# A change to a kernel

A Trainium2 kernel in Tile for eight cores. Each change is traced through the code before it is run; then its result is given, and at the end why.

## The inputs

From the reference program:

~~~python
kernel_name = 'mk_perceiver_d1_seqx_r2_f9faf3'
~~~

The reference program's inputs, by name, type and shape, before any split over the cores:

~~~text
x: bfloat16 [16, 64, 512]
ctx_1024: bfloat16 [16, 512, 512]
L0_xattn_Wq: bfloat16 [512, 1024]
L0_xattn_bq: bfloat16 [1024]
L0_xattn_Wk: bfloat16 [512, 1024]
L0_xattn_bk: bfloat16 [1024]
L0_xattn_Wv: bfloat16 [512, 1024]
L0_xattn_bv: bfloat16 [1024]
L0_xattn_Wo: bfloat16 [1024, 512]
L0_xattn_bo: bfloat16 [512]
L0_xattn_ln_gamma: bfloat16 [512]
L0_xattn_ln_beta: bfloat16 [512]
L0_attn_Wq: bfloat16 [512, 512]
L0_attn_bq: bfloat16 [512]
L0_attn_Wk: bfloat16 [512, 512]
L0_attn_bk: bfloat16 [512]
L0_attn_Wv: bfloat16 [512, 512]
L0_attn_bv: bfloat16 [512]
L0_attn_Wo: bfloat16 [512, 512]
L0_attn_bo: bfloat16 [512]
L0_ffn_W1: bfloat16 [8, 512, 2048]
L0_ffn_b1: bfloat16 [8, 2048]
L0_ffn_W2: bfloat16 [8, 2048, 512]
L0_ffn_b2: bfloat16 [8, 512]
L0_ffn_Wr: bfloat16 [512, 8]
L0_ffn_br: bfloat16 [8]
~~~

## The kernel

This version passes the check below. Parts that the changes do not touch are left out, as marked.

~~~python
import numpy as np
import concourse.bass as bass
import concourse.tile as tile
from concourse import mybir
from concourse.libnrt import (
    PhysicalAddress,
    get_dma_mask_from_physical,
    logical_to_physical_core_id,
)
BF = mybir.dt.bfloat16
F32 = mybir.dt.float32
I32 = mybir.dt.int32
# ... lines 13 to 25 left out
def _consts():
    import ml_dtypes
    ident = np.eye(128)
# ... lines 29 to 32 left out
    cb = np.concatenate([ident, tri, ones, iota, pair], axis=1).astype(ml_dtypes.bfloat16)
# ... lines 34 to 44 left out
    first = (np.arange(128) // 16 % 2 == 0).astype(float)
    half = np.stack([first * s, (1 - first) * s], axis=1)
    row = np.concatenate([128 * np.arange(1, 4), np.arange(1, 6)])
    cf = np.concatenate([rope, half, np.tile(row[None], (128, 1))], axis=1).astype(np.float32)
    return cb, cf
def _route(arm, targets):
    first = arm.logical - arm.logical % 8
# ... lines 52 to 68 left out
def kernel(tc, ins, outs):
# ... lines 70 to 72 left out
    cb_d = nc.inline_tensor(cb_np, name="cb_table")
# ... lines 74 to 78 left out
    with contextlib.ExitStack() as st:
        const = st.enter_context(tc.tile_pool(name="const", bufs=1))
        wpool = st.enter_context(tc.tile_pool(name="wpool", bufs=1))
        keep = st.enter_context(tc.tile_pool(name="keep", bufs=1))
        small = st.enter_context(tc.tile_pool(name="small", bufs=4))
# ... lines 84 to 86 left out
        wall = keep.tile([128, 4, 8], F32, name="wall")
        prt = keep.tile([128, 4, 512], BF, name="prt")
        fin = keep.tile([128, 8, 512], BF, name="fin")
        cb = const.tile([128, 514], BF, name="cb")
        cf = const.tile([128, 266], F32, name="cf")
        ident, tri, ones, iota = (cb[:, i * 128 : (i + 1) * 128] for i in range(4))
        pair2 = cb[:, 512:514]
        xin = keep.tile([128, 512], BF, name="xin")
# ... lines 95 to 108 left out
        cc = st.enter_context(
            tc.collective(replica_groups=groups, shared_outs=[xall[:], wall[:], prt[:], fin[:]], sems=6)
        )
        bpos = {}
        def bias_rows(eng, col, items):
            off = 0
            for nm, rows, ap in items:
                eng.dma_start(out=brow[off : off + rows, col, :], in_=ap)
                bpos[nm] = col * 128 + off
# ... lines 118 to 124 stand in the diff
            nc.scalar, 0,
            [(nm, 8, row_view(nm)) for nm in ("L0_xattn_bq", "L0_xattn_bk")],
        )
        nc.sync.dma_start(out=wk[:, :, 0:256], in_=wk_v[:, :, 0:256])
        nc.sync.dma_start(out=xin[:], in_=ins["x"].rearrange("b s d -> (b s) d"))
# ... lines 130 to 135 left out
        nc.sync.dma_start(out=cb[:, 128:514], in_=cb_d[:, 128:514])
# ... lines 137 to 141 left out
        aw = {}
        def load_aw(nm):
            t = wpool.tile([128, 4, 512], BF, name="a" + nm)
            nc.sync.dma_start(
                out=t[:], in_=ins["L0_attn_" + nm].rearrange("(k p) n -> p k n", p=128)
            )
            aw[nm] = t
        rowb = const.tile([128, 512], BF, name="rowb")
        nc.gpsimd.memset(rowb[:], 0.0)
        sel = const.tile([128, 4, 128], BF, name="sel")
        nc.gpsimd.memset(sel[:], 0.0)
        for i in range(4):
            nc.gpsimd.memset(sel[32 * i : 32 * i + 1, i, :], 1.0)
# ... lines 155 to 158 left out
        gb = const.tile([128, 2, 512], BF, name="gb")
# ... lines 160 to 182 left out
        b2_t = const.tile([8, 512], BF, name="b2_t")
        nc.sync.dma_start(out=b2_t[:], in_=ins["L0_ffn_b2"])
        wm = wpool.tile([128, 4, 8192], BF, name="wm")
# ... lines 186 to 194 left out
        def keep_warm(dst, n):
            for _ in range(n):
                nc.tensor.matmul(
                    dst, lhsT=zero[:, 0:128], rhs=zero[:], start=True, stop=True,
                    skip_group_check=True,
                )
        def ln_stats(chunks, between=None):
            stt = small.tile([128, 2, 6], F32, name="stt")
            for i, c in enumerate(chunks):
                nc.vector.bn_stats(out=stt[:, i, :], in_=c)
                if between is not None:
                    between(i)
            return ln_rstd(stt[:, 0 : len(chunks), :])
        def ln_rstd(stats):
            mv = small.tile([128, 2], F32, name="mv")
            nc.vector.bn_aggr(out=mv[:], in_=stats)
            lnv = small.tile([128, 1], F32, name="lnv")
            nc.scalar.activation(out=lnv[:], in_=mv[:, 1:2], func=ACT.Ln, bias=eps[:])
            rstd = small.tile([128, 1], F32, name="rstd")
            nc.scalar.activation(out=rstd[:], in_=lnv[:], func=ACT.Exp, scale=-0.5)
            return mv, rstd
        def normalize(dst, src, mv, rstd):
            nc.vector.tensor_scalar(
                out=dst, in0=src, scalar1=mv[:, 0:1], scalar2=rstd[:],
                op0=ALU.subtract, op1=ALU.mult,
            )
        x1 = keep.tile([128, 512], F32, name="x1")
        with (
            ph1,
            contextlib.ExitStack() as st1,
            tc.tile_pool(name="xa", bufs=1) as xa,
            tc.tile_pool(name="xw", bufs=3) as xw,
            tc.tile_pool(name="pp", bufs=3, space=bass.MemoryType.PSUM) as pp,
            tc.tile_pool(name="pt", bufs=3, space=bass.MemoryType.PSUM) as ptp,
            tc.tile_pool(name="ps", bufs=2, space=bass.MemoryType.PSUM) as psp,
        ):
            ctxT = xa.tile([128, 4, 1024], BF, name="ctxT")
            def ctx_transpose(r):
# ... lines 233 to 239 stand in the diff
            bt = const.tile([128, 256], F32, name="bt")
            bq8 = const.tile([128, 8], F32, name="bq8")
            xnT = xa.tile([128, 4, 128], BF, name="xnT")
            def bias_transpose(col):
                bt_ps = ptp.tile([128, 128], BF, name="bt_ps", tag="tr")
                nc.tensor.transpose(bt_ps[:], brow[:, col, :], ident)
                nc.vector.tensor_copy(out=bt[:, col * 128 : col * 128 + 128], in_=bt_ps[:])
            def x_transpose():
                tp = ptp.tile([128, 4, 128], BF, name="tp", tag="tr")
                for k in range(4):
                    nc.tensor.transpose(tp[:, k, :], xnb[:, k * 128 : (k + 1) * 128], ident)
                nc.vector.tensor_scalar_mul(out=xnT[:], in0=tp[:], scalar1=0.125)
            def q_proj(jj):
# ... lines 253 to 262 left out
                for h in range(2):
                    pr = slice(64 * h, 64 * h + 64)
                    nc.vector.tensor_tensor(
                        out=qbd[pr, jj * 4 : jj * 4 + 4, :, 64 * h : 64 * h + 64],
                        in0=qp[pr, :, :, :],
                        in1=bq8[pr, jj * 4 : jj * 4 + 4].unsqueeze(2).unsqueeze(3).to_broadcast([64, 4, 2, 64]),
                        op=ALU.add,
                    )
            PTs = {}
            pcT = xa.tile([128, 4, 8, 2, 2, 64], BF, name="pcT")
            kcs = {}
            Ps = {}
            def k_proj(i):
                b, j = divmod(i, 8)
                kp = pp.tile([128, 512], F32, name="kp", tag="big")
                for k in range(4):
                    nc.tensor.matmul(
                        kp[:],
                        lhsT=wk[:, k, j * 128 : (j + 1) * 128],
                        rhs=ctxT[:, k, b * 512 : (b + 1) * 512],
                        start=k == 0,
                        stop=k == 3,
                    )
                kc = xw.tile([128, 512], BF, name="kc", bufs=4)
                c0 = bpos["L0_xattn_bk"] + j
                nc.scalar.activation(
                    out=kc[:], in_=kp[:], func=ACT.Identity, bias=bt[:, c0 : c0 + 1]
                )
                kcs[i] = kc
            def scores(i):
                b, j = divmod(i, 8)
                sp = psp.tile([128, 512], F32, name="sp", tag="s")
                nc.tensor.matmul(sp[:], lhsT=qbd[:, j, b, :], rhs=kcs.pop(i)[:], start=True, stop=True)
                nmax = small.tile([128, 1], F32, name="nmax")
# ... lines 297 to 299 left out
                P = xw.tile([128, 512], BF, name="P")
                rs = small.tile([128, 1], F32, name="rs")
# ... lines 302 to 304 left out
                ri = small.tile([128, 1], F32, name="ri")
# ... lines 306 to 308 left out
            def p_transpose(i):
                b, j = divmod(i, 8)
                P = Ps.pop(i)
                pt = ptp.tile([128, 4, 128], BF, name="ptt", tag="tr")
                for kt in range(4):
                    nc.tensor.transpose(pt[:, kt, :], P[:, kt * 128 : (kt + 1) * 128], ident)
# ... lines 315 to 319 left out
            def p_ctx(b, hf, c):
# ... lines 321 to 329 left out
                (nc.vector.tensor_copy if c % 2 else nc.scalar.copy)(
                    out=pcT[:, c, 4 * hf : 4 * hf + 4, :, b, :],
                    in_=pc[:].rearrange("p (j h q) -> p j h q", j=4, h=2),
                )
            oT = xa.tile([128, 8, 128], BF, name="oT")
# ... lines 335 to 350 stand in the diff
                    in0=op_[:],
                    in1=bt[:, c0 + 4 * jj : c0 + 4 * jj + 4].unsqueeze(2).to_broadcast([128, 4, 128]),
                    op=ALU.add,
                )
# ... lines 355 to 362 stand in the diff
            xn = xa.tile([128, 512], F32, name="xn")
            nc.gpsimd.tensor_scalar(
# ... lines 365 to 383 stand in the diff
            nc.gpsimd.tensor_add(out=x1[:], in0=xin[:], in1=gb[:, 1, :])
            res = xn
            halves = (slice(0, 256), slice(256, 512))
            o_proj(1)
            yps = [pp.tile([128, 256], F32, name="yp", tag="big") for _ in halves]
            for jj in range(2):
                for yp, cs in zip(yps, halves):
                    if jj == 0:
                        nc.tensor.matmul(
                            yp[:], lhsT=sel[:, 0, :], rhs=rowb[:, cs], start=True, stop=False,
                        )
                    for j in range(4 * jj, 4 * jj + 4):
# ... lines 396 to 419 stand in the diff
        ordered = {mybir.EngineType.PE, mybir.EngineType.DVE, mybir.EngineType.Activation}
        def send_to_die(*parts):
            for arm in tc.SwitchCoreId([mybir.EngineType.Pool]):
                me = arm.logical % 8
                tg = [4 * (me // 4) + t for t in range(4)]
                for src, dst, sem in parts:
                    cc.remote_dma_fused(
                        [
# ... lines 428 to 432 left out
                            for t, (rid, pnc, m) in enumerate(_route(arm, tg))
                        ]
                    )
        with (
            tc.tile_pool(name="sa", bufs=1) as sa,
            tc.tile_pool(name="qps", bufs=3, space=bass.MemoryType.PSUM) as qps,
            tc.tile_pool(name="sps", bufs=1, space=bass.MemoryType.PSUM) as sps,
            tc.tile_pool(name="tps", bufs=1, space=bass.MemoryType.PSUM) as tps,
            tc.manual_schedule(engines=ordered),
        ):
            S = sps.tile([128, 4, 512], F32, name="S2")
            qr = sa.tile([128, 2, 2, 128], BF, name="qr")
            qm = sa.tile([128, 2, 2, 2, 128], BF, name="qm")
            k2 = sa.tile([128, 2, 2, 128], BF, name="k2")
            vbd = sa.tile([128, 2, 8, 66], BF, name="vbd")
            bvb = sa.tile([128, 4, 128], BF, name="bvb")
            c0 = bpos["L0_attn_bv"]
            nc.gpsimd.tensor_copy(
                out=bvb[:], in_=bt[:, c0 : c0 + 4].unsqueeze(2).to_broadcast([128, 4, 128])
            )
            nc.gpsimd.memset(vbd[:], 0.0)
            nc.gpsimd.tensor_copy(
# ... lines 455 to 460 stand in the diff
            nc.gpsimd.tensor_copy(out=wr32[:], in_=wr[:])
            nc.gpsimd.tensor_sub(
                out=db1[:], in0=bt[:, cb1 + 16 : cb1 + 32], in1=bt[:, cb1 : cb1 + 16]
            )
            nc.gpsimd.memset(kk[:, 0:1], 0.0)
            nc.gpsimd.memset(kk[:, 1:2], 1.0)
            mv, rstd = ln_stats([x1[:]])
            xnb = sa.tile([128, 512], BF, name="xnb2")
            normalize(xnb[:], x1[:], mv, rstd)
            rc_ps = qps.tile([128, 2, 8], F32, name="rc_ps", tag="q")
# ... lines 471 to 473 left out
            keep_warm(S[:, 0, :], 8)
            rc = sa.tile([128, 2, 8], F32, name="rc")
            nc.scalar.mul(out=rc[:, 0, :], in_=rc_ps[:, 0, :], mul=-1.0)
            nc.scalar.copy(out=rc[:, 1, :], in_=rc_ps[:, 1, :])
            xnT = sa.tile([128, 4, 192], BF, name="xnT2")
            tp = tps.tile([128, 4, 128], BF, name="tp2", tag="t")
            for k in range(4):
                nc.tensor.transpose(tp[:, k, :], xnb[:, k * 128 : (k + 1) * 128], ident)
            nc.vector.tensor_copy(out=xnT[:, :, 0:128], in_=tp[:])
            nc.scalar.copy(out=xnT[:, :, 128:192], in_=tp[:, :, 0:64])
            qk = {}
            for i, nm in ((2, "Wq"), (3, "Wk")):
                ps = qps.tile([128, 2, 2, 128], F32, name="qk_ps", tag="q")
                for par in range(2):
                    for jj in range(2):
                        cols = bass.ds(256 * jj + par, 128, 2)
                        nc.tensor.matmul(
                            ps[:, par, jj, :], lhsT=rowb[:, cols], rhs=sel[:, i, :], start=True, stop=False
                        )
                        for k in range(4):
                            nc.tensor.matmul(
                                ps[:, par, jj, :],
                                lhsT=aw[nm][:, k, cols],
                                rhs=xnT[:, k, 0:128],
# ... lines 498 to 510 stand in the diff
                        op=ALU.mult,
                    )
                if nm == "Wk":
                    nc.vector.tensor_scalar_mul(
                        out=qm[:, 0, :, :, :], in0=qr[:], scalar1=cf[:, 256:257]
                    )
                dst = qr if nm == "Wq" else k2
                for par in range(2):
                    nc.vector.tensor_add(
                        out=dst[:, par, :, :].rearrange("p j t -> p (j t)"),
# ... lines 521 to 527 stand in the diff
                for k in range(4):
                    nc.tensor.matmul(
                        vp[:],
                        lhsT=xnT[:, k, 64 * sw : 64 * sw + 128],
                        rhs=aw["Wv"][:, k, :],
# ... lines 533 to 536 left out
                for h in range(2):
                    pr = slice(64 * h, 64 * h + 64)
                    nc.scalar.copy(
                        out=vbd[pr, (h + sw) % 2, :, 32 * h : 32 * h + 32], in_=vv[pr, :, h, :]
                    )
            for hs in range(2):
                for jj in range(2):
                    for par in range(2):
                        for b in range(2):
                            bs = slice(64 * b, 64 * b + 64)
                            for r in range(4):
                                pr = slice(32 * r, 32 * r + 32)
                                c0 = (2 * jj + hs) * 64
                                nc.tensor.matmul(
                                    S[bs, r, c0 : c0 + 64],
                                    lhsT=qm[pr, hs, par, jj, bs],
                                    rhs=k2[pr, par, jj, bs],
                                    start=par == 0,
# ... lines 555 to 561 stand in the diff
            ET = sa.tile([128, 8, 128], BF, name="ET")
            zr = sa.tile([128, 8, 2], F32, name="zr")
            On = sa.tile([128, 8, 2, 32], BF, name="On")
            cT = sa.tile([128, 4, 128], BF, name="cT")
            for jj in range(2):
                Sj = S[:, :, 128 * jj : 128 * jj + 128].rearrange("p r (h n) -> p r h n", h=2)
                nc.vector.tensor_reduce(out=mx[:, jj, :, :], in_=Sj, axis=AX.X, op=ALU.max)
                nc.vector.tensor_tensor(
# ... lines 570 to 572 left out
                    op=ALU.subtract,
# ... lines 574 to 579 left out
            tp8 = tps.tile([128, 8, 128], BF, name="tp3", tag="t")
            ops = {}
            def e_transpose(jj):
                tp = tp8[:, 4 * jj : 4 * jj + 4, :]
                for r in range(4):
                    nc.tensor.transpose(tp[:, r, :], E[:, 4 * jj + r, :], ident)
                (nc.scalar.copy if jj else nc.vector.tensor_copy)(
                    out=ET[:, 4 * jj : 4 * jj + 4, :], in_=tp
                )
            def av(jj):
                ops = qps.tile([128, 4, 66], F32, name="ops", tag="q")
                for r in range(4):
                    for b in range(2):
                        bs = slice(64 * b, 64 * b + 64)
                        nc.tensor.matmul(
                            ops[bs, r, :], lhsT=ET[:, 4 * jj + r, bs], rhs=vbd[:, b, 4 * jj + r, :],
                            start=True, stop=True,
                        )
                rs4 = slice(4 * jj, 4 * jj + 4)
                nc.vector.reciprocal(out=zr[:, rs4, :], in_=ops[:, :, 64:66])
                nc.vector.tensor_tensor(
                    out=On[:, rs4, :, :].rearrange("p r h d -> p (r h) d"),
                    in0=ops[:, :, 0:64].rearrange("p r (h d) -> p r h d", h=2),
                    in1=zr[:, rs4, :].unsqueeze(3).to_broadcast([128, 4, 2, 32]),
                    op=ALU.mult,
                )
            def o_transpose(jj):
                tp = tps.tile([128, 2, 128], BF, name="tpo", tag="t")
                for i in range(2):
                    nc.tensor.transpose(
                        tp[:, i, :],
                        On[:, 4 * jj + 2 * i : 4 * jj + 2 * i + 2, :, :].rearrange("p r h d -> p (r h d)"),
                        ident,
                    )
# ... lines 614 to 665 stand in the diff
                out=lg[:], in0=lt[:], scalar=rstd[:], in1=rc[:, 1, :], op0=ALU.mult, op1=ALU.add
            )
            nm = small.tile([128, 1], F32, name="nm")
            nc.vector.tensor_reduce(out=nm[:], in_=lg[:], axis=AX.X, op=ALU.max, negate=True)
            ex = small.tile([128, 8], F32, name="ex")
            nc.scalar.activation(out=ex[:], in_=lg[:], func=ACT.Exp, bias=nm[:])
            nc.scalar.preload_act_table_set("gelu_and_others")
            t8 = small.tile([128, 8], F32, name="t8")
            nc.vector.max(out=t8[:], in_=lg[:])
            we = small.tile([128, 8], F32, name="we")
            wsum = small.tile([128, 1], F32, name="wsum")
            nc.vector.scalar_tensor_tensor(
                out=we[:], in0=lg[:], scalar=t8[:, 1:2], in1=ex[:],
                op0=ALU.is_ge, op1=ALU.mult, accum_out=wsum[:],
            )
            wrc = small.tile([128, 1], F32, name="wrc")
# ... lines 682 to 695 stand in the diff
        with (
            tc.tile_pool(name="fm", bufs=1) as fm,
            tc.tile_pool(name="fw", bufs=3) as fw,
            tc.tile_pool(name="acc", bufs=1, space=bass.MemoryType.PSUM) as accp,
            tc.tile_pool(name="gp", bufs=1, space=bass.MemoryType.PSUM) as gp,
# ... lines 701 to 711 stand in the diff
            pp_ = gp.tile([128, 5, 2], F32, name="pp_", tag="g")
            nc.tensor.matmul(pp_[:], lhsT=tri, rhs=m[:, 4:9, :], start=True, stop=False)
            for d in range(1, 5):
                nc.tensor.matmul(
                    pp_[:], lhsT=ones, rhs=m[:, 4 - d : 9 - d, :], start=False, stop=d == 4
                )
            mb = fm.tile([128, 4, 2], F32, name="mb")
            nc.vector.tensor_scalar(
                out=mb[:], in0=m[:, 4:8, :], scalar1=-BIG, scalar2=BIG, op0=ALU.mult, op1=ALU.add
            )
            posb = fm.tile([128, 2, 4], BF, name="posb")
            nc.vector.tensor_tensor(
                out=posb[:].rearrange("p e s -> p s e"), in0=pp_[:, 0:4, :], in1=mb[:], op=ALU.add
            )
            cnt = fm.tile([128, 2], F32, name="cnt")
            acc = [accp.tile([128, 512], F32, name=f"acc{s}") for s in range(4)]
            def one_hot(posk, wk):
                P = fw.tile([128, 4, 128], BF, name="Pg")
                Pw = fw.tile([128, 4, 128], BF, name="Pw")
# ... lines 731 to 738 left out
                nc.gpsimd.tensor_tensor(
                    out=Pw[:], in0=P[:], in1=wk.unsqueeze(2).to_broadcast(shp), op=ALU.mult,
                )
                return P, Pw
            def gather(P, Pw):
                xsel = fw.tile([128, 4, 128], BF, name="xsel")
                g = [
                    gp.tile([128, 2, 128], F32, name="gx", tag="g"),
                    hpp.tile([128, 2, 128], F32, name="gx2", tag="hp_"),
                ]
                for s2 in range(2):
                    for d2 in range(2):
                        for s in (2 * s2, 2 * s2 + 1):
                            for i in range(2):
                                dt = 2 * d2 + i
                                nc.tensor.matmul(
                                    g[d2][:, i, :], lhsT=xall[:, s, dt * 128 : (dt + 1) * 128],
                                    rhs=P[:, s, :], start=s == 0 and i == 0, stop=s == 3,
                                    skip_group_check=True,
                                )
                nc.vector.tensor_copy(out=xsel[:, 0:2, :], in_=g[0][:])
                nc.scalar.copy(out=xsel[:, 2:4, :], in_=g[1][:])
                ct_ps = gp.tile([128, 4, 128], BF, name="ct_ps", tag="g")
                for s in range(4):
                    nc.tensor.transpose(ct_ps[:, s, :], Pw[:, s, :], ident)
# ... lines 764 to 770 stand in the diff
                    hp_ = hpp.tile([128, 4, 128], F32, name="hp_", tag="hp_")
                    for i in range(4):
                        ht = 4 * h4 + i
                        for k in range(4):
                            nc.tensor.matmul(
                                hp_[:, i, :], lhsT=w1f(k, ht), rhs=xsel[:, k, :],
                                start=k == 0, stop=k == 3,
                            )
# ... lines 779 to 792 stand in the diff
                        skip_group_check=True,
                    )
            def own_expert(e):
# ... lines 796 to 802 stand in the diff
            hcnt = fm.tile([128, 2], F32, name="hcnt")
            dpos = fm.tile([128, 4], F32, name="dpos")
            dw = fm.tile([128, 4], F32, name="dw")
            it2 = fm.tile([128, 5], F32, name="it2")
            nit = fm.tile([128, 2], F32, name="nit")
            nii = fm.tile([128, 1], I32, name="nii")
            def overflow_setup():
                nc.vector.tensor_tensor(
                    out=ov[:],
                    in0=cnt[:].unsqueeze(2).to_broadcast([128, 2, 3]),
                    in1=cf[:, 258:261].unsqueeze(1).to_broadcast([128, 2, 3]),
                    op=ALU.is_gt,
                )
                nc.vector.tensor_reduce(out=hcnt[:], in_=ov[:], axis=AX.X, op=ALU.add)
                nc.vector.tensor_sub(out=dpos[:], in0=pos[:, 1, :], in1=pos[:, 0, :])
                nc.vector.tensor_sub(out=dw[:], in0=wown[:, :, 1], in1=wown[:, :, 0])
            def overflow_count():
                nc.vector.tensor_add(out=nit[:, 0:1], in0=hcnt[:, 0:1], in1=hcnt[:, 1:2])
                nc.vector.tensor_scalar(
                    out=it2[:], in0=cf[:, 261:266], scalar1=nit[:, 0:1], scalar2=None, op0=ALU.is_lt
                )
                nc.vector.tensor_reduce(out=nit[:, 1:2], in_=it2[:], axis=AX.X, op=ALU.add)
                nc.vector.tensor_copy(out=nii[:], in_=nit[:, 1:2])
            def piece_params(kt):
                ek = fw.tile([128, 1], F32, name="ek")
# ... lines 828 to 830 left out
                eki = fw.tile([128, 1], I32, name="eki")
                nc.vector.tensor_copy(out=eki[:], in_=ek[:])
                er = nc.values_load(
                    eki[0:1, 0:1], engines=[mybir.EngineType.PE], min_val=0, max_val=1,
                    skip_runtime_bounds_check_because="the result of a comparison",
                )
                noff = fw.tile([128, 1], F32, name="noff")
                nc.vector.scalar_tensor_tensor(
                    out=noff[:], in0=ek[:], scalar=hcnt[:, 0:1], in1=kt, op0=ALU.mult, op1=ALU.subtract
                )
                nc.vector.tensor_scalar(
                    out=noff[:], in0=noff[:], scalar1=128.0, scalar2=-128.0, op0=ALU.mult, op1=ALU.add
                )
                posf = fw.tile([128, 4], F32, name="posf")
                posk = fw.tile([128, 4], BF, name="posk")
                wk_ = fw.tile([128, 4], F32, name="wk_")
                nc.vector.scalar_tensor_tensor(
                    out=posf[:], in0=dpos[:], scalar=ek[:], in1=pos[:, 0, :], op0=ALU.mult, op1=ALU.add
                )
                nc.vector.tensor_scalar_add(out=posk[:], in0=posf[:], scalar1=noff[:])
                nc.vector.scalar_tensor_tensor(
                    out=wk_[:], in0=dw[:], scalar=ek[:], in1=wown[:, :, 0], op0=ALU.mult, op1=ALU.add
                )
                P, Pw = one_hot(posk[:], wk_[:])
                b1k = fw.tile([128, 16], F32, name="b1k")
                nc.vector.scalar_tensor_tensor(
                    out=b1k[:], in0=db1[:], scalar=ek[:], in1=bt[:, cb1 : cb1 + 16],
                    op0=ALU.mult, op1=ALU.add,
                )
                def w(which, a, b):
# ... lines 861 to 867 stand in the diff
            g0 = gather(*one_hot(posb[:, 0, :], wown[:, :, 0]))
            pos = fm.tile([128, 2, 4], F32, name="pos")
            nc.vector.tensor_tensor(
                out=pos[:].rearrange("p e s -> p s e"), in0=pp_[:, 0:4, :], in1=mb[:], op=ALU.add
# ... lines 872 to 875 left out
            P, Pw, ex2 = piece_params(kk[:, 0:1])
            overflow_count()
            nit_v = nc.values_load(
                nii[0:1, 0:1], min_val=0, max_val=5,
# ... lines 880 to 888 stand in the diff
                ffn(*g3, ex3, False)
                nc.vector.tensor_scalar_add(out=kk[:, 1:2], in0=kk[:, 1:2], scalar1=1.0)
            for cs in halves:
                for s in range(4):
                    (nc.vector.tensor_copy if s % 2 else nc.scalar.copy)(
                        out=ps_[:, s, cs], in_=acc[s][:, cs]
                    )
        send_to_die(
            (lambda t: ps_[:, t, halves[0]], lambda q: prt[:, q, halves[0]], 2),
            (lambda t: ps_[:, t, halves[1]], lambda q: prt[:, q, halves[1]], 3),
        )
        fo = late.tile([128, 512], BF, name="fo")
# ... lines 901 to 914 stand in the diff
                    first = arm.logical - me
                    ph = logical_to_physical_core_id(first, arm.node_id_4 & 1, trn_type="TRN2")
                    pa = PhysicalAddress.from_phys(ph)
                    full = get_dma_mask_from_physical(arm.pa.phys, ph)
                    mk = sum(1 << e for e in [e for e in range(16) if full >> e & 1][:8])
                    cc.remote_dma_fused(
                        [
                            bass.RemoteDMATransfer(
                                dma_engine_mask=mk,
                                srcs=[fo[:, cs]],
                                dsts=[
                                    bass.Dst(
                                        fin[:, me, cs], rid=pa.rid, pnc=pa.pnc,
# ... lines 928 to 933 left out
                    if me == 0:
                        cc.wait_inc(cc.sems[4 + i], 64, acquire=[fin[:, :, cs]])
                        store.dma_start(
                            out=out.rearrange("(r b) s d -> (b s) r d", b=2)[:, :, cs],
                            in_=fin[:, :, cs],
                        )
~~~

## The check

Each version is built for the chip and then run in the instruction-level simulator with its race detector on. The run must end, and the outputs must be finite and agree with the reference within bounds. A version can fail by a data race, a semaphore race, a deadlock, NaN or inf, wrong values, a read of memory that it has not written, or a refusal by the build. The simulator fills memory that was never written with NaN and refuses most reads of bytes that still belong to an earlier tile. Tile gives a tile its slot at its first write; tiles of one tag take their slots in the order in which the code first writes them, while other ready work may be reordered; a deadlock over slots is found when the kernel is built.

## Change 1, to the kernel above

~~~diff
--- before.py
+++ after.py
@@ -118,7 +118,8 @@
                 off += rows
         def row_view(nm):
             return ins[nm].rearrange("(r f) -> r f", f=128)
-        nc.sync.dma_start(out=cb[:, 0:128], in_=cb_d[:, 0:128])
+        base = nc.vector.snap((nc.vector.partition_id() % 4) * 2, min_val=0, max_val=6)
+        nc.scalar.dma_start(out=cb[:, 0:128], in_=cb_d[:, 0:128])
         nc.sync.dma_start(out=ctxn[:, 0:2, :], in_=ctx_v[:, 0:2, :])
         nc.scalar.dma_start(out=ctxn[:, 2:4, :], in_=ctx_v[:, 2:4, :])
         bias_rows(
@@ -233,7 +234,7 @@
                 tp = ptp.tile([128, 4, 128], BF, name="tp", tag="tr")
                 for k in range(4):
                     nc.tensor.transpose(tp[:, k, :], ctxn[:, r, k * 128 : (k + 1) * 128], ident)
-                copy = (nc.vector.tensor_copy, nc.scalar.copy)[r % 2]
+                copy = nc.scalar.copy if r in (2, 5, 7) else nc.vector.tensor_copy
                 copy(out=ctxT[:, :, r * 128 : (r + 1) * 128], in_=tp[:])
             st1.enter_context(tc.manual_schedule(engines={mybir.EngineType.PE}))
             keep_warm(pp.tile([128, 512], F32, name="warm_ps", tag="big")[:], 6)
@@ -335,16 +336,17 @@
             def o_proj(jj):
                 c0 = bpos["L0_xattn_bv"]
                 op_ = pp.tile([128, 4, 128], F32, name="op_", tag="big")
-                for j in range(4):
-                    for c in range(4):
+                for c in range(4):
+                    for j in range(4):
                         for h in range(2):
                             n0 = (4 * jj + j) * 128 + 64 * h
                             nc.tensor.matmul(
                                 op_[64 * h : 64 * h + 64, j, :],
                                 lhsT=wv[:, c, n0 : n0 + 64],
                                 rhs=pcT[:, c, 4 * jj + j, h, :, :],
-                                start=c == 0,
+                                start=c == 0 and j == 0,
                                 stop=c == 3,
+                                skip_group_check=True,
                             )
                 nc.vector.tensor_tensor(
                     out=oT[:, 4 * jj : 4 * jj + 4, :],
@@ -355,8 +357,6 @@
             K, S, T, C, Q, PC = k_proj, scores, p_transpose, ctx_transpose, q_proj, p_ctx
             for r in range(4):
                 C(r)
-            bias_transpose(0)
-            nc.vector.tensor_scalar_mul(bq8[:], bt[:, 0:8], 0.125)
             mv, rstd = ln_stats([xin[:]])
             xnb = xa.tile([128, 512], BF, name="xnb")
             normalize(xnb[:], xin[:], mv, rstd)
@@ -365,19 +365,20 @@
                 out=xn[:], in0=xin[:], scalar1=mv[:, 0:1], scalar2=rstd[:],
                 op0=ALU.subtract, op1=ALU.mult,
             )
-            K(0), K(1), K(2), x_transpose(), Q(0), K(3), S(0), K(4), S(1), C(4), Q(1)
+            K(0), bias_transpose(0)
+            nc.vector.tensor_scalar_mul(bq8[:], bt[:, 0:8], 0.125)
+            K(1), x_transpose(), K(2), Q(0), K(3), K(4), S(0), S(1), C(4), Q(1)
             K(5), S(2), C(5), S(3), T(0), K(6), S(4), C(6), T(1)
             K(7), S(5), C(7), T(2), bias_transpose(1), S(6), T(3)
             K(8), PC(0, 0, 0), S(7), T(4)
             K(9), PC(0, 0, 1), S(8), T(5)
             K(10), PC(0, 0, 2), S(9), T(6)
             K(11), PC(0, 0, 3), S(10), T(7), T(8)
-            K(12), PC(0, 1, 0), S(11), T(9)
-            K(13), PC(0, 1, 1), S(12), T(10)
-            K(14), PC(0, 1, 2), S(13), T(11)
-            K(15), PC(0, 1, 3), S(14), T(12)
-            PC(1, 0, 0), S(15), T(13)
-            PC(1, 0, 1), T(14), PC(1, 0, 2), PC(1, 0, 3), T(15)
+            K(12), S(11), T(9), K(13), S(12), T(10), K(14), S(13), T(11)
+            K(15), S(14), T(12), PC(0, 1, 0), S(15), T(13), PC(0, 1, 1), T(14)
+            PC(0, 1, 2), PC(0, 1, 3), T(15)
+            for c in range(4):
+                PC(1, 0, c)
             o_proj(0)
             for c in range(4):
                 PC(1, 1, c)
@@ -396,24 +397,28 @@
                         nc.tensor.matmul(
                             yp[:], lhsT=oT[:, j, :], rhs=wo[:, j, cs], start=False, stop=j == 7,
                         )
-            for yp, cs in zip(yps, halves):
-                nc.vector.tensor_add(out=res[:, cs], in0=xn[:, cs], in1=yp[:])
             keep_warm(psp.tile([128, 512], F32, name="warm_ps", tag="s")[:], 8)
-            mv, rstd = ln_stats([res[:, 0:256], res[:, 256:512]])
-            nc.vector.scalar_tensor_tensor(
-                out=res[:], in0=res[:], scalar=mv[:, 0:1], in1=gb[:, 0, :],
-                op0=ALU.subtract, op1=ALU.mult,
-            )
-            nc.vector.scalar_tensor_tensor(
-                out=x1[:], in0=res[:], scalar=rstd[:], in1=x1[:], op0=ALU.mult, op1=ALU.add
-            )
+            with tc.manual_schedule(engines={mybir.EngineType.DVE}):
+                stt = small.tile([128, 2, 6], F32, name="stt")
+                for i, (yp, cs) in enumerate(zip(yps, halves)):
+                    nc.vector.tensor_add(out=res[:, cs], in0=xn[:, cs], in1=yp[:])
+                    nc.vector.bn_stats(out=stt[:, i, :], in_=res[:, cs])
+                mv, rstd = ln_rstd(stt[:])
+                nc.vector.scalar_tensor_tensor(
+                    out=res[:], in0=res[:], scalar=mv[:, 0:1], in1=gb[:, 0, :],
+                    op0=ALU.subtract, op1=ALU.mult,
+                )
+                nc.vector.scalar_tensor_tensor(
+                    out=x1[:], in0=res[:], scalar=rstd[:], in1=x1[:], op0=ALU.mult, op1=ALU.add
+                )
         late = st.enter_context(tc.tile_pool(name="late", bufs=1))
-        x2h = keep.tile([128, 512], BF, name="x2h")
-        x2l = keep.tile([128, 512], BF, name="x2l")
         xs = xin
         wsm = keep.tile([128, 8], F32, name="wsm")
         x2 = late.tile([128, 512], F32, name="x2")
         wT = late.tile([8, 128], BF, name="wT")
+        wsb = late.tile([128, 8], BF, name="wsb")
+        m = late.tile([128, 9, 2], BF, name="m")
+        nc.gpsimd.memset(m[:], 0.0)
         db1 = late.tile([128, 16], F32, name="db1")
         kk = late.tile([128, 2], F32, name="kk")
         cb1 = bpos["b1"]
@@ -455,6 +460,8 @@
                 out=vbd[:, :, :, 64:66].rearrange("p b h c -> p (b h) c"),
                 in_=pair2.unsqueeze(1).to_broadcast([128, 16, 2]),
             )
+            cfb = sa.tile([128, 256], BF, name="cfb")
+            nc.gpsimd.tensor_copy(out=cfb[:], in_=cf[:, 0:256])
             id32 = sa.tile([128, 128], F32, name="id32")
             nc.gpsimd.tensor_copy(out=id32[:], in_=ident)
             wr32 = sa.tile([128, 4, 8], F32, name="wr32")
@@ -498,13 +505,18 @@
                                 start=False,
                                 stop=k == 3,
                             )
+                raw = sa.tile([128, 2, 4, 64], BF, name=f"raw_{i}")
+                nc.scalar.copy(
+                    out=raw[:].rearrange("p a b n -> p (a b n)"),
+                    in_=ps[:].rearrange("p a b n -> p (a b n)"),
+                )
                 t0 = sa.tile([128, 2, 4, 64], BF, name=f"t0_{i}")
                 t1 = sa.tile([128, 2, 4, 64], BF, name=f"t1_{i}")
                 for t, c in ((t0, 0), (t1, 128)):
                     nc.vector.tensor_tensor(
                         out=t[:],
-                        in0=ps[:].rearrange("p par j (b n) -> p par (j b) n", b=2),
-                        in1=cf[:, c : c + 128]
+                        in0=raw[:],
+                        in1=cfb[:, c : c + 128]
                         .rearrange("p (par n) -> p par n", par=2)
                         .unsqueeze(2)
                         .to_broadcast([128, 2, 4, 64]),
@@ -521,7 +533,7 @@
                         in0=t0[:, par, :, :].rearrange("p j t -> p (j t)"),
                         in1=t1[:, 1 - par, :, :].rearrange("p j t -> p (j t)"),
                     )
-                if nm == "Wq":
+                if nm == "Wk":
                     nc.scalar.mul(out=qm[:, 1, :, :, :], in_=qr[:], mul=cf[:, 257:258])
             for sw in range(2):
                 vp = qps.tile([128, 512], F32, name="v2p", tag="q")
@@ -555,7 +567,14 @@
                                     stop=par == 1,
                                     tile_position=(32 * r, 64 * b),
                                 )
-            keep_warm(qps.tile([128, 512], F32, name="warm_q", tag="q")[:], 5)
+            yps = [qps.tile([128, 256], F32, name="yp2", tag="q") for _ in halves]
+            for yp, cs in zip(yps, halves):
+                nc.tensor.matmul(yp[:], lhsT=sel[:, 1, :], rhs=rowb[:, cs], start=True, stop=False)
+                for j in range(4):
+                    nc.tensor.matmul(
+                        yp[:], lhsT=bvb[:, j, :], rhs=aw["Wo"][:, j, cs], start=False, stop=False
+                    )
+            keep_warm(qps.tile([128, 512], F32, name="warm_q", tag="q")[:], 2)
             mx = sa.tile([128, 2, 4, 2], F32, name="mx")
             Pf = sa.tile([128, 2, 4, 2, 64], F32, name="Pf")
             E = sa.tile([128, 8, 128], BF, name="E")
@@ -614,52 +633,44 @@
                 (nc.vector.tensor_copy if jj else nc.scalar.copy)(
                     out=cT[:, 2 * jj : 2 * jj + 2, :], in_=tp[:]
                 )
-            def wo_const(i):
-                nc.tensor.matmul(
-                    S[:, i, 0:256], lhsT=sel[:, 1, :], rhs=rowb[:, halves[i]], start=True, stop=False
-                )
-                for j in range(4):
-                    nc.tensor.matmul(
-                        S[:, i, 0:256], lhsT=bvb[:, j, :], rhs=aw["Wo"][:, j, halves[i]],
-                        start=False, stop=False,
-                    )
             def wo_part(i, js):
                 for j in js:
                     nc.tensor.matmul(
-                        S[:, i, 0:256], lhsT=cT[:, j, :], rhs=aw["Wo"][:, j, halves[i]],
+                        yps[i][:], lhsT=cT[:, j, :], rhs=aw["Wo"][:, j, halves[i]],
                         start=False, stop=j == 3,
                     )
-            e_transpose(0), wo_const(0), av(0), e_transpose(1), wo_const(1), av(1)
+            e_transpose(0), av(0), e_transpose(1), av(1)
             o_transpose(0), wo_part(0, (0, 1)), o_transpose(1), wo_part(1, (0, 1))
             wo_part(0, (2, 3)), wo_part(1, (2, 3))
             x2T = sa.tile([128, 4, 128], F32, name="x2T")
-            lp = qps.tile([128, 8], F32, name="lp", tag="q")
+            xts = [
+                tps.tile([128, 2, 128], F32, name="xt0", tag="t"),
+                qps.tile([128, 2, 128], F32, name="xt1", tag="q"),
+            ]
+            lp = S[:, 0, 0:8]
             stt = small.tile([128, 2, 6], F32, name="stt")
             for i, cs in enumerate(halves):
-                nc.vector.tensor_add(out=x2[:, cs], in0=S[:, i, 0:256], in1=x1[:, cs])
+                nc.vector.tensor_add(out=x2[:, cs], in0=yps[i][:], in1=x1[:, cs])
             for i, cs in enumerate(halves):
-                for k in (2 * i, 2 * i + 1):
+                for k in range(2):
                     nc.tensor.transpose(
-                        S[:, 2 + i, (k % 2) * 128 : (k % 2) * 128 + 128],
-                        x2[:, k * 128 : (k + 1) * 128], id32[:],
+                        xts[i][:, k, :], x2[:, (2 * i + k) * 128 : (2 * i + k + 1) * 128], id32[:]
                     )
                 nc.vector.bn_stats(out=stt[:, i, :], in_=x2[:, cs])
-                nc.scalar.copy(
-                    out=x2T[:, 2 * i : 2 * i + 2, :].rearrange("p k t -> p (k t)"),
-                    in_=S[:, 2 + i, 0:256],
-                )
+            nc.scalar.copy(out=x2T[:, 0:2, :], in_=xts[0][:])
+            mv, rstd = ln_rstd(stt[:])
+            nc.vector.tensor_copy(out=x2T[:, 2:4, :], in_=xts[1][:])
             for k in range(4):
                 nc.tensor.matmul(
-                    lp[:], lhsT=x2T[:, k, :], rhs=wr32[:, k, :], start=k == 0, stop=k == 3,
-                )
-            mv, rstd = ln_rstd(stt[:])
+                    lp, lhsT=x2T[:, k, :], rhs=wr32[:, k, :], start=k == 0, stop=k == 3,
+                )
             x2c = sa.tile([128, 512], F32, name="x2c")
             nc.vector.tensor_scalar_sub(out=x2c[:], in0=x2[:], scalar1=mv[:, 0:1])
             nc.scalar.mul(out=xs[:], in_=x2c[:], mul=rstd[:])
             send_to_die((lambda t: xs[:], lambda q: xall[:, q, :], 0))
             lt = small.tile([128, 8], F32, name="lt")
             nc.vector.scalar_tensor_tensor(
-                out=lt[:], in0=rc[:, 0, :], scalar=mv[:, 0:1], in1=lp[:], op0=ALU.mult, op1=ALU.add
+                out=lt[:], in0=rc[:, 0, :], scalar=mv[:, 0:1], in1=lp, op0=ALU.mult, op1=ALU.add
             )
             lg = small.tile([128, 8], F32, name="lg")
             nc.vector.scalar_tensor_tensor(
@@ -682,14 +693,7 @@
             nc.vector.reciprocal(out=wrc[:], in_=wsum[:])
             nc.vector.tensor_scalar_mul(out=wsm[:], in0=we[:], scalar1=wrc[:])
             send_to_die((lambda t: wsm[:], lambda q: wall[:, q, :], 1))
-            keep_warm(S[:, 0, :], 10)
-            wsb = sa.tile([128, 8], BF, name="wsb")
-            nc.vector.tensor_copy(out=wsb[:], in_=wsm[:])
-            wt_ps = tps.tile([8, 128], BF, name="wt_ps", tag="t")
-            nc.tensor.transpose(wt_ps[:], wsb[:], ident)
-            nc.scalar.copy(out=wT[:], in_=wt_ps[:])
-            nc.scalar.copy(out=x2h[:], in_=x2[:])
-            nc.gpsimd.tensor_sub(out=x2l[:], in0=x2[:], in1=x2h[:])
+            keep_warm(S[:, 3, :], 16)
         cc.wait_inc(cc.sems[1], 16, acquire=[wall[:]])
         cc.wait_inc(cc.sems[0], 16, acquire=[xall[:]])
         ps_ = late.tile([128, 4, 512], BF, name="ps_")
@@ -701,11 +705,7 @@
             tc.tile_pool(name="hp", bufs=2, space=bass.MemoryType.PSUM) as hpp,
             tc.tile_pool(name="yp", bufs=1, space=bass.MemoryType.PSUM) as ypp,
         ):
-            pid = nc.vector.partition_id()
-            base = nc.vector.snap((pid % 4) * 2, min_val=0, max_val=6)
             wv_own = wall[:, :, bass.ds(base, 2)]
-            m = fm.tile([128, 9, 2], BF, name="m")
-            nc.vector.memset(m[:], 0.0)
             nc.vector.tensor_single_scalar(out=m[:, 4:8, :], in_=wv_own, scalar=0.0, op=ALU.is_gt)
             wown = fm.tile([128, 4, 2], F32, name="wown")
             nc.vector.tensor_copy(out=wown[:], in_=wv_own)
@@ -764,7 +764,7 @@
                 ct = fw.tile([128, 4, 128], BF, name="ct")
                 nc.vector.tensor_copy(out=ct[:], in_=ct_ps[:])
                 return xsel, ct
-            def ffn(xsel, ct, expert, first):
+            def ffn(xsel, ct, expert, first, split=False):
                 w1f, w2f, b1f = expert
                 hT = fw.tile([128, 16, 128], BF, name="hT")
                 for h4 in range(4):
@@ -779,14 +779,30 @@
                         nc.scalar.activation(
                             out=hT[:, ht, :], in_=hp_[:, i, :], func=ACT.Gelu, bias=b1f(ht)
                         )
-                y = ypp.tile([128, 512], F32, name="y", tag="y")
+                yb = fw.tile([128, 512], BF, name="yb")
+                if split:
+                    ys = [
+                        ypp.tile([128, 256], F32, name="y0", tag="y"),
+                        gp.tile([128, 256], F32, name="y1", tag="g"),
+                    ]
+                else:
+                    y = ypp.tile([128, 512], F32, name="y", tag="y")
                 for ht in range(16):
-                    nc.tensor.matmul(
-                        y[:], lhsT=hT[:, ht, :], rhs=w2f(ht), start=ht == 0, stop=ht == 15
-                    )
-                yb = fw.tile([128, 512], BF, name="yb")
-                nc.vector.tensor_copy(out=yb[:, 0:256], in_=y[:, 0:256])
-                nc.scalar.copy(out=yb[:, 256:512], in_=y[:, 256:512])
+                    if split:
+                        for y, lo in zip(ys, (0, 256)):
+                            nc.tensor.matmul(
+                                y[:], lhsT=hT[:, ht, :], rhs=w2f(ht, lo, lo + 256),
+                                start=ht == 0, stop=ht == 15,
+                            )
+                    else:
+                        nc.tensor.matmul(
+                            y[:], lhsT=hT[:, ht, :], rhs=w2f(ht, 0, 512), start=ht == 0, stop=ht == 15
+                        )
+                if split:
+                    nc.vector.tensor_copy(out=yb[:, 0:256], in_=ys[0][:])
+                    nc.scalar.copy(out=yb[:, 256:512], in_=ys[1][:])
+                else:
+                    nc.vector.tensor_copy(out=yb[:], in_=y[:])
                 for s in range(4):
                     nc.tensor.matmul(
                         acc[s][:], lhsT=ct[:, s, :], rhs=yb[:], start=first, stop=True,
@@ -796,7 +812,7 @@
                 c0 = bpos["b1"] + 16 * e
                 return (
                     lambda k, ht: wm[:, e, k * 2048 + ht * 128 : k * 2048 + ht * 128 + 128],
-                    lambda ht: wm[:, 2 + e, ht * 512 : ht * 512 + 512],
+                    lambda ht, lo, hi: wm[:, 2 + e, ht * 512 + lo : ht * 512 + hi],
                     lambda ht: bt[:, c0 + ht : c0 + ht + 1],
                 )
             ov = fm.tile([128, 2, 3], F32, name="ov")
@@ -861,7 +877,7 @@
                     return wm[:, bass.ds(er + 2 * which, 1), a:b].rearrange("p a b -> p (a b)")
                 expert = (
                     lambda k, ht: w(0, k * 2048 + ht * 128, k * 2048 + ht * 128 + 128),
-                    lambda ht: w(1, ht * 512, ht * 512 + 512),
+                    lambda ht, lo, hi: w(1, ht * 512 + lo, ht * 512 + hi),
                     lambda ht: b1k[:, ht : ht + 1],
                 )
                 return P, Pw, expert
@@ -880,9 +896,16 @@
                 skip_runtime_bounds_check_because="a sum of five comparisons",
             )
             ffn(*g0, own_expert(0), True)
+            nc.vector.tensor_copy(out=wsb[:], in_=wsm[:])
+            wt_ps = gp.tile([8, 128], BF, name="wt_ps", tag="g")
+            nc.tensor.transpose(wt_ps[:], wsb[:], ident)
+            nc.vector.tensor_copy(out=wT[:], in_=wt_ps[:])
+            wb_ps = gp.tile([128, 512], F32, name="wb_ps", tag="g")
+            nc.tensor.matmul(wb_ps[:], lhsT=wT[:], rhs=b2_t[:], start=True, stop=True)
+            nc.vector.tensor_add(out=x2[:], in0=x2[:], in1=wb_ps[:])
             g2 = gather(P, Pw)
             ffn(*g1, own_expert(1), False)
-            ffn(*g2, ex2, False)
+            ffn(*g2, ex2, False, True)
             with tc.For_i(0, nit_v, 1):
                 P, Pw, ex3 = piece_params(kk[:, 1:2])
                 g3 = gather(P, Pw)
@@ -901,14 +924,10 @@
         with tc.tile_pool(name="fs", bufs=1, space=bass.MemoryType.PSUM) as fsp:
             fs = [fsp.tile([128, 256], F32, name=f"fs{i}") for i in range(2)]
             for i, cs in enumerate(halves):
-                nc.tensor.matmul(fs[i][:], lhsT=ident, rhs=x2h[:, cs], start=True, stop=False)
-                nc.tensor.matmul(fs[i][:], lhsT=ident, rhs=x2l[:, cs], start=False, stop=False)
-                nc.tensor.matmul(fs[i][:], lhsT=wT[:], rhs=b2_t[:, cs], start=False, stop=False)
-            for i, cs in enumerate(halves):
                 cc.wait_inc(cc.sems[2 + i], 16, acquire=[prt[:, :, cs]])
                 for s in range(4):
-                    nc.tensor.matmul(fs[i][:], lhsT=ident, rhs=prt[:, s, cs], start=False, stop=s == 3)
-                (nc.vector.tensor_copy if i else nc.scalar.copy)(out=fo[:, cs], in_=fs[i][:])
+                    nc.tensor.matmul(fs[i][:], lhsT=ident, rhs=prt[:, s, cs], start=s == 0, stop=s == 3)
+                nc.vector.tensor_add(out=fo[:, cs], in0=fs[i][:], in1=x2[:, cs])
                 store = nc.sync
                 for arm in tc.SwitchCoreId([mybir.EngineType.Pool, mybir.EngineType.SP]):
                     me = arm.logical % 8
~~~

### Trace

1. The diff, hunk by hunk.
 - Hunk 1: `base` is snapped early on the vector engine; the `cb[:, 0:128]` load moves from the sync queue to the scalar queue.
 - Hunk 2: `ctx_transpose` chooses the scalar copy for r in (2, 5, 7).
 - Hunk 3: `o_proj` loops c outside j, with `start=c == 0 and j == 0`, in one bank `op_`, tag "big".
 - Hunk 4: `bias_transpose(0)` and the `bq8` multiply leave their place before `ln_stats([xin[:]])`.
 - Hunk 5: they return after `K(0)`; the order of K, S, T, PC changes (tags "big", "tr", "s", `kc` bufs=4, `P` bufs=3).
 - Hunk 6: the layer norm tail goes under a DVE manual schedule; `x2h`/`x2l` go; `wsb` and `m` move to `late`.
 - Hunks 7 to 9: `cfb`, `raw`, and the `qm[:, 1]` write moves to the "Wk" pass.
 - Hunks 10 to 12: `yps` in tag "q" replaces S for the output projection; `xts` are new; `lp` becomes `S[:, 0, 0:8]`; `keep_warm` uses `S[:, 3, :]`.
 - Hunks 13 to 17: `base`/`m` setup goes, `ffn` gains `split`, `w2f` takes lo and hi.
 - Hunks 18 and 19: `wb_ps` is added into `x2`; the final sum adds `x2` on the vector engine.

2. Hunks 1 and 2. `ident` is `cb[:, 0:128]`, and its load is still traced before the first transpose, so Tile orders it. Both copies in `ctx_transpose` read PSUM `tp` on engines with a PSUM port and write disjoint columns of `ctxT`. Closed by those lines.

3. Hunk 3. Does dropping `start` for j = 1..3 lose values? `op_` is [128, 4, 128] fp32, 2048 bytes, one bank. At c=0, j=0, h=0 the output is partitions 0 to 63, so the flag clears quadrants 0 and 1 over the bank; h=1 clears quadrants 2 and 3. The Trainium skill's PSUM page says a matmul without the flag overwrites where the bit is clear, so j=1 at c=0 overwrites columns 128 to 255, and c=1..3 accumulate. Middle trip c=2, j=2 adds; last trip c=3, j=3 adds. Sums come out as before.

4. Hunks 4 and 5, the bias. Who writes `bt` before its first read? `bt = const.tile([128, 256], F32, name="bt")` is only declared. The one printed writer is in `bias_transpose`: `nc.vector.tensor_copy(out=bt[:, col * 128 : col * 128 + 128], in_=bt_ps[:])`. The new line is `K(0), bias_transpose(0)`, and Python evaluates it left to right. K is `k_proj`, which in its own body issues
 `nc.scalar.activation(out=kc[:], in_=kp[:], func=ACT.Identity, bias=bt[:, c0 : c0 + 1])`
 with `c0 = bpos["L0_xattn_bk"] + j`. The rows were entered with `bias_rows(nc.scalar, 0, [... ("L0_xattn_bq", "L0_xattn_bk")])`, 8 rows each, so bk has off = 8 and `bpos` = 0*128 + 8 = 8. For i = 0, j = 0 the read is `bt[:, 8:9]`.

5. Could anything have written column 8 earlier? Between the declaration of `bt` and `K(0)` the executed statements are the manual schedule entry, `keep_warm`, `C(0)` to `C(3)`, `ln_stats`, `normalize` and the `xn` operation. The left-out lines from 253 to 262, 297 to 299, 315 to 319 and 321 to 329 stand inside functions not yet called. `bias_transpose(0)` used to come before `ln_stats`, and that statement is deleted there.

6. Could the scheduler repair the order? Dependencies are taken from the traced order. The activation is traced as a read with no earlier writer; the later copy into `bt[:, 0:128]` is a write after that read, so it is held behind the activation. Deferring the activation until the copy ran would invert that edge. For `K(1)` the copy is already traced, so `bt[:, 9:10]` is proper; only i = 0 is hit. The tile also has no slot before its first write, which is the same read-first defect.

7. Consequence for i = 0: the bias of 128 partitions comes from bytes never written, which the simulator fills with NaN. The read is met at the first key projection, before any value from it could reach an output.

8. Hunk 5, slots. K(4) now precedes S(0), with `kc` bufs=4. K(4)'s matmuls write only `kp`; the fifth `kc` write waits for S(0)'s read, and S(0) follows on TensorE without needing `kc` 4. `kp` 4 is then evacuated before Q(1) exhausts three "big" slots. No cycle shows. P lags two to three tiles: S(3) needs only `sp`, and T(0) frees `P`. PC(0,1,c) now comes after T(12), so more transposed tiles stay alive; their allocation is in lines left out and cannot be judged.

9. Hunk 6. `m` is zeroed by GpSimd in SBUF in full, then the slice 4:8 is overwritten in traced order. The DVE block writes `stt` 0 and 1 before `ln_rstd(stt[:])`.

10. Hunks 7 to 9. `cfb` is written from `cf[:, 0:256]` before the loop reads it. `raw` is written by the scalar engine in full. `qm[:, 1]` reads `qr` in the "Wk" pass, after the "Wq" adds wrote both `par` halves.

11. Hunks 10 to 12. Tag "q" has three slots: two `yp2` tiles stay open until the `x2` adds, and `warm_q`, `ops` 0 and `ops` 1 pass through the third in turn; `xt1` follows. Banks: S 4 + 3 + 1 = 8. `lp` in bank 0 of S starts with k == 0 after the softmax reads of S, and `S[:, 3, :]` is another bank.

12. Hunks 13 to 19. `wsb`, `wT` and `wb_ps` are each written before being read; `wT` is [8, 128] against `b2_t` [8, 512]. In `split`, y0 and y1 sit in separate banks, and both own-expert and piece lambdas accept lo and hi. `x2` is updated before the final `tensor_add`. These do not fail by what is printed.

13. Weighing. One fault is certain under every schedule: the activation of `K(0)` reads `bt[:, 8:9]` ahead of its only writer. The unseen lines in step 8 are merely a possibility. Forecast: the check stops on a read of never-written memory; a NaN report or a build stop over the unplaced tile would be other faces of the same defect.

Verdict before the run: it reads memory that it has not written, or goes out of bounds (chance of passing: 4 in 100).

### Result

The version read memory that it had not written, or went out of bounds.

~~~text
concourse.bass_interp.WorkerFailure: Worker process crashed during simulation: 1 (exit code 1), 2 (exit code 1), 3 (exit code 1), 4 (exit code 1), 5 (exit code 1), 6 (exit code 1), 7 (exit code 1), 8 (exit code 1)
Worker 1 raised RuntimeError: Attempt to read data for sbuf tensor bt_214 (id: 33) accessed memory that's uninitialized
(The other workers' errors are in this exception's `raised`, and on stderr.)
~~~

## Trying a fix

Step 4 found it: the message's uninitialized `bt_214` is the tile `bt`, which the activation of `K(0)` reads at `bt[:, 8:9]`. The repair must trace `bias_transpose(0)` before `K(0)`; swapping those two calls supplies this and keeps the rest of the new order.

~~~diff
--- before.py
+++ after.py
@@ -366,5 +366,5 @@
                 op0=ALU.subtract, op1=ALU.mult,
             )
-            K(0), bias_transpose(0)
+            bias_transpose(0), K(0)
             nc.vector.tensor_scalar_mul(bq8[:], bt[:, 0:8], 0.125)
             K(1), x_transpose(), K(2), Q(0), K(3), K(4), S(0), S(1), C(4), Q(1)
~~~

The copy into `bt[:, 0:128]` is now traced before the activation of `K(0)`, so that read waits for it, and `bq8` is still written before `Q(0)`. Tag "tr" keeps its sequence of tiles, and the key projections take no other slot. The failing version was built and reached the simulator, which speaks against a slot deadlock. What remains is a later fault that the first stop hid, in the bf16 rotary values, the shared bank of `op_` or the new tail; none shows in the printed lines. Chance of passing: 88 in 100.

The patched version passed the check.

The run confirms that tracing `bias_transpose(0)` ahead of `K(0)` ends the uninitialized read; the patched version was not run on a chip. The patch cures the fault. It gives up the transpose's place behind the first projection's matmuls on TensorE, whose order is manual. Issuing the transpose and its copy between the last `kp` matmul and the activation in `k_proj` would keep that place. So the try's "must" is too strict: only the copy into `bt` has to be traced before the activation, not before the whole of `K(0)`. No run tested the change's other hunks alone.

## Why change 1 failed

The deciding rule is that Tile takes a dependency from the order in which the code issues instructions, so a read issued before its writer waits for nothing. Before the change, the old call ahead of `ln_stats([xin[:]])` put the writer of `bt[:, 0:128]` before every key projection and before `bq8`.

A chip would be harmed too (not run): the first `kc` would get whatever those SBUF bytes held as its bias, since nothing on the chip makes the read wait for a copy ordered after it.

The trace in hindsight. The forecast was right, by the real cause, and steps 4 to 6 decided it.

One detail of step 5 is false: the manual schedule entry and the first `keep_warm` stand before the declaration of `bt`, not between it and `K(0)`. Neither touches `bt`, so the conclusion holds. Step 6's remark that the tile "has no slot before its first write" did not show as a build stop: the simulator reported the read, so the alternatives in step 13 are settled.

Step 8 left open the allocation of the transposed tiles that the `PC` calls read, which stands in left-out lines. The patched version keeps the new order of projections and `PC` calls and passes, so that doubt ends there.

To carry over. When a helper that fills a shared tile is moved beside a call that reads the tile inside its own body, list the instructions in the order Python issues them and check that the writer is traced before the first read.
